# A change to a kernel

A Trainium2 kernel in Tile for eight cores. Each change is traced through the code before it is run; then its result is given, and at the end why.

## The inputs

From the reference program:

~~~python
kernel_name = 'mk_adj_preln_d2_adj_r2_2b9f6e'
~~~

The reference program's inputs, by name, type and shape, before any split over the cores:

~~~text
x: bfloat16 [3327, 256]
adj: bfloat16 [3327, 3327]
L0_gnn_W_sa: bfloat16 [256, 256]
L0_gnn_a_sa: bfloat16 [1, 512]
L0_gnn_W_gcnb: bfloat16 [256, 256]
L0_gnn_b_gcnb: bfloat16 [256]
L0_gnn_Wa: bfloat16 [1, 512]
L0_gnn_ba: bfloat16 [1]
L0_gnn_Wb: bfloat16 [1, 512]
L0_gnn_bb: bfloat16 [1]
L1_gnn_W: bfloat16 [256, 256]
L1_gnn_b: bfloat16 [256]
~~~

## The kernel

This version passes the check below.

~~~python
from contextlib import ExitStack
from concourse import mybir
import concourse.bass as bass
from concourse.libnrt import PhysicalAddress
from concourse.masks import make_identity
from concourse.replica_groups import get_dma_mask_from_physical, logical_to_physical_core_id
BF = mybir.dt.bfloat16
F32 = mybir.dt.float32
U16 = mybir.dt.uint16
ALU = mybir.AluOpType
ACT = mybir.ActivationFunctionType
N = 3327
D = 256
R = 416
HX = 262
CH = [(0, 128), (128, 128), (256, 128), (384, 32)]
H1 = 256
W2 = R - H1
EPS = 1e-5
BIG = 32768.0
def input_shard_spec():
    return {}
def kernel(tc, ins, outs):
    with tc.sbuf_pool(name="sb", bufs=1) as sb, tc.psum_pool(name="ps", bufs=1) as ps, tc.manual_schedule():
        def group(name, w):
            return [sb.tile([128, 8, w], BF, name=f"{name}{c}", tag=f"{name}{c}") for c in range(3)] + [
                sb.tile([128, 2, w], BF, name=f"{name}3", tag=f"{name}3")]
        hg, h2g = group("hg", HX), group("h2g", D)
        og = [sb.tile([n, 8, D], BF, name=f"og{c}", tag=f"og{c}") for c, (o, n) in enumerate(CH)]
        with ExitStack() as stack:
            pid = body(tc, ins, outs, sb, ps, stack, hg, h2g, og)
        out = outs[0]
        sp, act = tc.nc.sync, tc.nc.scalar
        with tc.If(pid == 0):
            for c, (o, n) in enumerate(CH):
                sp.dma_start(out=out[0:7 * R, :].rearrange("(r l) f -> l r f", l=R)[o:o + n], in_=og[c][:, 0:7, :])
                act.dma_start(out=out[2911 + o:2911 + o + n, :], in_=og[c][:, 7, :])
def to_rank0(tc, cc, dsts, srcs, sems, done):
    for arm in tc.SwitchCoreId([mybir.EngineType.Pool], n=512):
        rank = arm.logical % 8
        target = logical_to_physical_core_id(arm.logical - rank, arm.node_id_4)
        pa = PhysicalAddress.from_phys(target, node_id=arm.node_id_4)
        mask = get_dma_mask_from_physical(int(arm) % 128, target)
        for dst, src, sem in zip(dsts, srcs, sems):
            cc.remote_dma(dst[:, rank, :], src, remote_sem=sem, local_sem=done, pid=pa.pnc, routing_id=pa.rid,
                          dma_engine_mask=mask)
        if rank == 0:
            inc = sum(bin(get_dma_mask_from_physical(logical_to_physical_core_id(arm.logical + r, arm.node_id_4),
                                                     target)).count("1") for r in range(8))
            for dst, sem in zip(dsts, sems):
                cc.wait_inc(sem, inc, acquire=[dst[:]])
        cc.wait_inc(done, bin(mask).count("1") * len(srcs), acquire_for_writing=srcs, block_collective=True)
def body(tc, ins, outs, sb, ps, stack, hg, h2g, og):
    nc = tc.nc
    x, adj = ins["x"], ins["adj"]
    pe, dve, act, pool, sp = nc.tensor, nc.vector, nc.scalar, nc.gpsimd, nc.sync
    def S(shape, dt, name, tag=None):
        return sb.tile(shape, dt, name=name, tag=tag or name)
    def P(shape, dt, tag, bufs=1):
        return ps.tile(shape, dt, name=f"p_{tag}", tag=tag, bufs=bufs)
    def TR(shape, dt=F32):
        return P(shape, dt, "tr", 3)
    pid = sp.partition_id()
    base = nc.s_assert_within(sp.snap(pid * R - (pid + 1) // 8), 0, N - R,
                               skip_runtime_bounds_check_because="pid is in range(8)")
    rows = S([12, 128], BF, "rows")
    act.dma_start(out=rows[0:4, :], in_=ins["L0_gnn_a_sa"][0, :].rearrange("(q p) -> q p", p=128))
    wsa = S([128, 2, D], BF, "wsa")
    act.dma_start(out=wsa[:], in_=ins["L0_gnn_W_sa"].rearrange("(k p) o -> p k o", p=128))
    act.dma_start(out=rows[4:8, :], in_=ins["L0_gnn_Wa"][0, :].rearrange("(q p) -> q p", p=128))
    act.dma_start(out=rows[8:12, :], in_=ins["L0_gnn_Wb"][0, :].rearrange("(q p) -> q p", p=128))
    dum = S([1, 1], F32, "dum")
    dve.memset(dum[:], 0.0)
    act.activation(dum[:], dum[:], ACT.Exp)
    xo = S([128, 4, D], BF, "xo")
    sp.dma_start(out=xo[:, 0, :], in_=x[bass.ds(base, 128), :])
    sp.dma_start(out=xo[:, 1:3, :], in_=x[bass.ds(base + 128, 256), :].rearrange("(c p) f -> p c f", p=128))
    sp.dma_start(out=xo[:32, 3, :], in_=x[bass.ds(base + 384, 32), :])
    A = [S([104, 4, 832], BF, f"A{b}") for b in range(4)]
    pool.memset(A[3][:, :, R:R + 1], 0.0)
    def load_adj(b):
        segs = [(0, 832 * b, 832)] if b < 3 else [(0, 2496, 416), (417, 2912, 415)]
        for o, s, n in segs:
            sp.dma_start(out=A[b][:, :, o:o + n],
                         in_=adj[bass.ds(base, R), s:s + n].rearrange("(c p) f -> p c f", p=104))
    load_adj(0)
    load_adj(1)
    wb = S([128, 2, 258], BF, "wb")
    brow = S([128, 258], BF, "brow")
    pool.memset(brow[:], 0.0)
    w1 = S([128, 2, D], BF, "w1")
    b1row = S([128, D], BF, "b1row")
    pool.memset(b1row[:], 0.0)
    def late_loads():
        load_adj(2)
        load_adj(3)
        sp.dma_start(out=wb[:, :, 0:D], in_=ins["L0_gnn_W_gcnb"].rearrange("(k p) o -> p k o", p=128))
        sp.dma_start(out=brow[0:1, 0:D], in_=ins["L0_gnn_b_gcnb"][:].rearrange("(a f) -> a f", a=1))
        sp.dma_start(out=brow[0:1, D:D + 1], in_=ins["L0_gnn_ba"][:].rearrange("(a f) -> a f", a=1))
        sp.dma_start(out=brow[0:1, D + 1:D + 2], in_=ins["L0_gnn_bb"][:].rearrange("(a f) -> a f", a=1))
        sp.dma_start(out=w1[:], in_=ins["L1_gnn_W"].rearrange("(k p) o -> p k o", p=128))
        sp.dma_start(out=b1row[0:1, :], in_=ins["L1_gnn_b"][:].rearrange("(a f) -> a f", a=1))
    zz = S([128, 512], BF, "zz")
    pool.memset(zz[:], 0.0)
    ident = S([128, 128], BF, "ident")
    make_identity(nc, ident[:])
    identf = S([128, 128], F32, "identf")
    make_identity(nc, identf[:])
    ones = S([128, 128], BF, "ones")
    pool.memset(ones[:], 1.0)
    onesf = S([128, 1], F32, "onesf")
    pool.memset(onesf[:], 1.0)
    mhalf = S([128, 4], F32, "mhalf")
    pool.memset(mhalf[:], -0.5)
    one_row = S([128, 128], BF, "one_row")
    pool.memset(one_row[:], 0.0)
    pool.memset(one_row[0:1, :], 1.0)
    hx = S([128, 4, HX], BF, "hx")
    pool.memset(hx[:, :, D:D + 2], 1.0)
    cc = stack.enter_context(
        tc.collective(replica_groups=[list(range(8))], shared_outs=[t[:] for t in hg + h2g + og], sems=13))
    def zero_bank(t):
        pe.matmul(t, zz[:, 0:128], zz[:], start=True, stop=False, skip_group_check=True)
    bank = {}
    for t in ("A1", "A2", "E2"):
        bank[t] = P([128, 512], F32, t)
    def warm(n):
        for _ in range(n):
            pe.matmul(bank["E2"][:], zz[:, 0:128], zz[:], start=False, stop=False, skip_group_check=True)
    zero_bank(bank["E2"][:])
    warm(1)
    rt = TR([128, 12], BF)
    pe.transpose(rt[:], rows[:], ident[:12, :12])
    rc = S([128, 12], BF, "rc")
    dve.tensor_copy(rc[:], rt[:])
    wT = S([128, 2, D], BF, "wT")
    wtp = TR([128, 2, D], BF)
    for oc in range(2):
        for k in range(2):
            pe.transpose(wtp[:, oc, k * 128:(k + 1) * 128], wsa[:, k, oc * 128:(oc + 1) * 128], ident[:])
    dve.tensor_copy(wT[:], wtp[:])
    abc = S([128, 4, 128], BF, "abc")
    act.copy(abc[:], rc[:, 0:4].unsqueeze(2).to_broadcast([128, 4, 128]))
    vps = TR([128, 2, D])
    for s in range(2):
        for oc in range(2):
            pe.matmul(vps[:, s, :], abc[:, 2 * s + oc, :], wT[:, oc, :], start=(oc == 0), stop=(oc == 1))
    for t in ("A1", "A2"):
        zero_bank(bank[t][:])
    warm(4)
    vbc = S([128, 2, D], F32, "vbc")
    act.copy(vbc[:], vps[:])
    xn = S([128, 4, D], F32, "xn")
    scr = S([128, D], F32, "scr")
    st = S([128, 4, 6], F32, "st")
    mv = S([128, 4, 2], F32, "mv")
    dve.memset(mv[:], 1.0)
    rstd = S([128, 4], F32, "rstd")
    nmr = S([128, 4], F32, "nmr")
    sl = S([128, 4], F32, "sl")
    dve.memset(sl[:], 0.0)
    sr = S([128, 4], F32, "sr")
    ve = S([128, 4], F32, "ve")
    def stats(cs):
        bstats(cs)
        astats(cs)
    def bstats(cs):
        for c in cs:
            n = CH[c][1]
            dve.bn_stats(st[:n, c, :], xo[:n, c, :])
    def astats(cs):
        for c in cs:
            n = CH[c][1]
            dve.bn_aggr(mv[:n, c, :], st[:n, c, :])
        lo, hi = cs[0], cs[-1] + 1
        dve.tensor_scalar(ve[:, lo:hi], mv[:, lo:hi, 1], EPS, None, op0=ALU.add)
        pool.tensor_tensor(rstd[:, lo:hi], ve[:, lo:hi], mhalf[:, lo:hi], op=ALU.pow)
    def shift(lo, hi):
        dve.scalar_tensor_tensor(nmr[:, lo:hi], mv[:, lo:hi, 0], -1.0, rstd[:, lo:hi], op0=ALU.mult, op1=ALU.mult)
    def normed(c, eng):
        n = CH[c][1]
        cs = slice(c, c + 1)
        eng.tensor_scalar(xn[:n, c, :], xo[:n, c, :], rstd[:n, cs], nmr[:n, cs], op0=ALU.mult, op1=ALU.add)
    def relu1(c):
        n = CH[c][1]
        cs = slice(c, c + 1)
        act.activation(hx[:n, c, 0:D], xo[:n, c, :], ACT.Relu, bias=nmr[:n, cs], scale=rstd[:n, cs])
    def right_score(c):
        n = CH[c][1]
        cs = slice(c, c + 1)
        dve.scalar_tensor_tensor(scr[:n, :], xn[:n, c, :], 0.0, vbc[:n, 1, :], op0=ALU.max, op1=ALU.mult,
                                 accum_out=sr[:n, cs])
    def right_score_out(c):
        n = CH[c][1]
        cs = slice(c, c + 1)
        dve.tensor_scalar(hx[:n, c, D + 2:D + 4].bitcast(F32), sr[:n, cs], -0.99, None, op0=ALU.mult)
        act.activation(hx[:n, c, D + 4:D + 6].bitcast(F32), sr[:n, cs], ACT.Exp, scale=-0.01)
    def left_score(c):
        n = CH[c][1]
        dve.scalar_tensor_tensor(scr[:n, :], xn[:n, c, :], 0.0, vbc[:n, 0, :], op0=ALU.max, op1=ALU.mult,
                                 accum_out=sl[:n, c:c + 1])
    def bcast(cc, dst, src, c, sem):
        if c < 3:
            inc = cc.remote_dma_broadcast_einops(dst[c][:].bitcast(U16), src[:, c, :].bitcast(U16), remote_sem=sem,
                                                 repeat="R p f -> S p R f")
        else:
            inc = cc.remote_dma_broadcast_einops(dst[3][:].bitcast(U16).rearrange("p t f -> p (t f)"),
                                                 src[:32, 3, :].bitcast(U16),
                                                 remote_sem=sem, repeat="R (t p) f -> S (R p) (t f)",
                                                 sizes=dict(t=2))
        cc.wait_inc(sem, inc, acquire=[dst[c][:]])
    sems = cc.sems
    wg = S([128, 2, 2], BF, "wg")
    def gate_weights():
        dve.tensor_copy(wb[:, :, D], rc[:, 4:6])
        dve.tensor_copy(wb[:, :, D + 1], rc[:, 8:10])
        dve.tensor_copy(wg[:, :, 0], rc[:, 6:8])
        dve.tensor_copy(wg[:, :, 1], rc[:, 10:12])
    prs = {}
    for b in range(4):
        for c in range(3):
            prs[(b, c)] = [(2 * b, c), (2 * b + 1, c)]
    prs[(None, 3)] = [(0, 3), (1, 3)]
    Ar = S([104, 4, 2, 8, 16], BF, "Ar")
    def gather_rem(b):
        src = A[b][:].rearrange("i c (r l) -> i c r l", l=R)
        for t in range(2):
            lo = 384 + 16 * t
            pool.tensor_copy(Ar[:, :, t, 2 * b:2 * b + 2, :], src[:, :, :, lo:lo + 16])
    adjT, mT = {}, {}
    seq = [(b, c) for c in range(3) for b in range(2)] + [(b, c) for b in (2, 3) for c in range(3)] + [(None, 3)]
    tps = {}
    def transp(p):
        key = seq[p]
        b = key[0]
        tp = TR([128, 2, 512], BF)
        for k, (r, c) in enumerate(prs[key]):
            for ci in range(4):
                if c < 3:
                    off = (r % 2) * R + c * 128
                    src = A[b][:, ci, off:off + 128]
                else:
                    src = Ar[:, ci, r, :, :].rearrange("i r l -> i (r l)")
                pe.transpose(tp[:, k, ci * 104:(ci + 1) * 104], src, ident[:104, :104])
        tps[p] = tp
    def evac(p, eng):
        at = S([128, 2, R], BF, f"adjT{p}")
        if eng is act:
            act.copy(at[:], tps[p][:, :, 0:R])
        else:
            dve.tensor_copy(at[:], tps[p][:, :, 0:R])
        adjT[seq[p]] = at
    def mask(p):
        mt = S([128, 2, R], BF, f"mT{p}")
        dve.tensor_scalar(mt[:], adjT[seq[p]][:], 0.0, -BIG, op0=ALU.is_equal, op1=ALU.mult)
        mT[seq[p]] = mt
    cu = S([128, 4], F32, "cu")
    sln = S([128, R], F32, "sln")
    def left_rows():
        slp = P([128, 512], F32, "E10")
        for c, (o, n) in enumerate(CH):
            pe.matmul(slp[:, o:o + n], sl[:n, c:c + 1].to_broadcast([n, 128]), identf[:n, :n], start=True, stop=True)
        act.mul(sln[:], slp[:, 0:R], -0.99)
        act.activation(cu[:], sl[:], ACT.Exp, scale=0.01)
    hT = S([128, 2, R], BF, "hT")
    def own_hT():
        tp = TR([128, 2, 512], BF)
        for d in range(2):
            for c, (o, n) in enumerate(CH):
                pe.transpose(tp[:, d, o:o + n], hx[:n, c, d * 128:(d + 1) * 128], ident[:n, :n])
        act.copy(hT[:], tp[:, :, 0:R])
    after_sends = S([32, 1], F32, "after_sends")
    stats([0])
    stats([1, 2])
    transp(0)
    transp(2)
    shift(0, 1)
    normed(0, dve)
    relu1(0)
    stats([3])
    right_score(0)
    right_score_out(0)
    shift(1, 3)
    bcast(cc, hg, hx, 0, sems[0])
    normed(1, pool)
    relu1(1)
    evac(0, act)
    left_score(0)
    shift(3, 4)
    right_score(1)
    normed(2, pool)
    right_score_out(1)
    relu1(2)
    bcast(cc, hg, hx, 1, sems[1])
    transp(4)
    warm(2)
    left_score(1)
    normed(3, pool)
    right_score(2)
    evac(2, act)
    right_score_out(2)
    relu1(3)
    bcast(cc, hg, hx, 2, sems[2])
    left_score(2)
    right_score(3)
    left_score(3)
    right_score_out(3)
    bcast(cc, hg, hx, 3, sems[3])
    sp.dma_start(out=after_sends[:], in_=hx[0:32, 3, D + 4:D + 6].bitcast(F32))
    late_loads()
    transp(1)
    warm(2)
    evac(1, dve)
    left_rows()
    evac(4, act)
    mask(0)
    transp(3)
    warm(2)
    gather_rem(0)
    mask(1)
    gather_rem(1)
    evac(3, dve)
    hv = [S([128, 8, 258], BF, f"hv{c}") for c in range(3)] + [S([128, 2, 258], BF, "hv3")]
    A1 = bank["A1"][:].rearrange("p (d n) -> p d n", d=2)
    A2 = bank["A2"][:, 0:2 * W2].rearrange("p (d n) -> p d n", d=2)
    E1 = [P([128, 512], F32, f"E1{c}") for c in range(2)]
    E2 = bank["E2"][:, 0:2 * W2].rearrange("p (d n) -> p d n", d=2)
    T2 = bank["A2"][:, 2 * W2:3 * W2]
    e1, e2 = {}, {}
    ws = {}
    NF = 8
    ef = {}
    def scores(s, lo, n):
        key = seq[s]
        w = sb.tile([128, 2, R], F32, name="w", tag="w", bufs=3)[:, :, 0:n]
        for k, (r, c) in enumerate(prs[key]):
            dve.scalar_tensor_tensor(w[:, k, :], sln[:, lo:lo + n], hg[c][:, r, D + 2:D + 4].bitcast(F32),
                                     mT[key][:, k, lo:lo + n], op0=ALU.add, op1=ALU.min)
        ws[(s, lo)] = w
    def scores1(s):
        scores(s, 0, R if s < NF else H1)
    def weights1(s):
        if s < NF:
            if s % 4 == 0:
                ef[s // 4] = S([128, 4, 2, R], BF, f"ef{s // 4}", f"A{s // 4}")
            e = ef[s // 4][:, s % 4, :, :]
            act.activation(e, ws[(s, 0)], ACT.Exp)
            e1[s], e2[s] = e[:, :, 0:H1], e[:, :, H1:R]
        else:
            e = sb.tile([128, 2, H1], BF, name="e1", tag="e1", bufs=4)
            act.activation(e[:], ws[(s, 0)], ACT.Exp)
            e1[s] = e
    def weights2(s):
        e = sb.tile([128, 2, W2], BF, name="e2", tag="e2", bufs=5)
        act.activation(e[:], ws[(s, H1)], ACT.Exp)
        e2[s] = e
    def values(s):
        for r, c in prs[seq[s]]:
            pool.tensor_scalar(hv[c][:, r, :], hg[c][:, r, 0:258], hg[c][:, r, D + 4:D + 6].bitcast(F32), 1.0,
                               op0=ALU.mult, op1=ALU.mult)
    def agg_a(s, dst, lo, n):
        key = seq[s]
        for k, (r, c) in enumerate(prs[key]):
            for d in range(2):
                pe.matmul(dst[:, d, :], hg[c][:, r, d * 128:(d + 1) * 128], adjT[key][:, k, lo:lo + n],
                          start=False, stop=False, skip_group_check=True)
    def agg_e1(s):
        for k, (r, c) in enumerate(prs[seq[s]]):
            for i in range(2):
                pe.matmul(E1[i][:, 0:258], e1[s][:, k, i * 128:(i + 1) * 128], hv[c][:, r, :],
                          start=(s == 0 and k == 0), stop=(s == 12 and k == 1))
    def agg_e2(s):
        for k, (r, c) in enumerate(prs[seq[s]]):
            for d in range(2):
                pe.matmul(E2[:, d, :], hv[c][:, r, d * 128:(d + 1) * 128], e2[s][:, k, :],
                          start=False, stop=False, skip_group_check=True)
    def sum_e2(ss):
        g = 0
        for s in ss:
            for k, (r, c) in enumerate(prs[seq[s]]):
                pe.matmul(T2[32 * g:32 * g + 1, :], hv[c][:, r, D:D + 1], e2[s][:, k, :],
                          start=False, stop=False, skip_group_check=True, tile_position=(0, 32 * g))
                g += 1
    AT = S([128, 2, R], BF, "AT")
    x05 = S([128, 4, D], F32, "x05")
    t1 = S([128, 4, D], F32, "t1")
    g = S([128, 4, 2], F32, "g")
    pool.memset(g[:], 0.5)
    ET = S([128, 2, R], BF, "ET")
    x1 = S([128, 4, D], F32, "x1")
    y = S([128, 4, D], F32, "y")
    h2 = S([128, 4, D], BF, "h2")
    st2 = S([128, 4, 6], F32, "st2")
    mv2 = S([128, 4, 2], F32, "mv2")
    pool.memset(mv2[:], 1.0)
    rs2 = S([128, 4], F32, "rs2")
    ca = S([128, 4], F32, "ca")
    gate_weights()
    def gcn_branch(c):
        o, n = CH[c]
        xb = TR([128, 258])
        for d in range(2):
            pe.matmul(xb[:n, :], AT[:, d, o:o + n], wb[:, d, :], start=(d == 0), stop=False, skip_group_check=True)
        pe.matmul(xb[:n, :], one_row[:, :n], brow[:], start=False, stop=False, skip_group_check=True)
        for d in range(2):
            pe.matmul(xb[:n, D:D + 2], hT[:, d, o:o + n], wg[:, d, :], start=False, stop=(d == 1),
                      skip_group_check=True)
        act.activation(g[:n, c, :], xb[:n, D:D + 2], ACT.Tanh, scale=0.5)
        dve.tensor_scalar(g[:n, c, :], g[:n, c, :], 0.5, 0.5, op0=ALU.mult, op1=ALU.add)
        dve.tensor_scalar(t1[:n, c, :], xb[:n, 0:D], g[:n, c, 1:2], None, op0=ALU.mult)
    def gate(lo, hi, total):
        dve.scalar_tensor_tensor(ca[:, lo:hi], cu[:, lo:hi], EPS, total, op0=ALU.mult, op1=ALU.add)
        dve.reciprocal(ca[:, lo:hi], ca[:, lo:hi])
        dve.tensor_tensor(ca[:, lo:hi], g[:, lo:hi, 0], ca[:, lo:hi], op=ALU.mult)
    def attn_branch(c):
        o, n = CH[c]
        cs = slice(c, c + 1)
        xa = TR([128, D])
        for d in range(2):
            pe.matmul(xa[:n, :], ET[:, d, o:o + n], wsa[:, d, :], start=(d == 0), stop=(d == 1))
        dve.scalar_tensor_tensor(y[:n, c, :], xa[:n, :], ca[:n, cs], t1[:n, c, :], op0=ALU.mult, op1=ALU.add)
        act.activation(y[:n, c, :], y[:n, c, :], ACT.Tanh, scale=0.5)
    def residual(c):
        n = CH[c][1]
        dve.scalar_tensor_tensor(x1[:n, c, :], y[:n, c, :], 0.5, x05[:n, c, :], op0=ALU.mult, op1=ALU.add)
        dve.bn_stats(st2[:n, c, :], x1[:n, c, :])
    def norm2(lo, hi):
        for c in range(lo, hi):
            n = CH[c][1]
            dve.bn_aggr(mv2[:n, c, :], st2[:n, c, :])
        dve.tensor_scalar(ve[:, lo:hi], mv2[:, lo:hi, 1], EPS, None, op0=ALU.add)
        pool.tensor_tensor(rs2[:, lo:hi], ve[:, lo:hi], mhalf[:, lo:hi], op=ALU.pow)
        for c in range(lo, hi):
            n = CH[c][1]
            dve.tensor_scalar(y[:n, c, :], x1[:n, c, :], mv2[:n, c, 0:1], 0.0, op0=ALU.subtract, op1=ALU.max)
    def norm2_apply(lo, hi):
        for c in range(lo, hi):
            n = CH[c][1]
            act.mul(h2[:n, c, :], y[:n, c, :], rs2[:n, c:c + 1])
            bcast(cc, h2g, h2, c, sems[4 + c])
    LAG = 3
    late_t = {3: 6, 4: 7, 5: 8, 6: 9, 7: 10, 8: 11, 9: 12}
    for s in range(13):
        scores1(s)
        if s == 0:
            transp(5)
            evac(5, act)
        if s + 2 < 13:
            mask(s + 2)
        if s in (5, 8):
            gather_rem(2 if s == 5 else 3)
        values(s)
        agg_a(s, A1, 0, H1)
        if s in late_t:
            transp(late_t[s])
        if s == 12:
            act.copy(AT[:, :, 0:H1], A1)
        if s >= 1:
            weights1(s - 1)
        if s in late_t:
            evac(late_t[s], act)
        if s == 2:
            own_hT()
        if s >= LAG:
            agg_e1(s - LAG)
    msum = [S([128, 2, R], BF, f"msum{i}") for i in range(3)]
    def mask_sum(acc, eng, terms):
        first, second = (mT[seq[i]] for i in terms[:2])
        eng.tensor_tensor(msum[acc][:], first[:], second[:], op=ALU.add)
        for i in terms[2:]:
            mask_add(acc, i, eng)
    def mask_add(acc, i, eng=dve):
        eng.tensor_tensor(msum[acc][:], msum[acc][:], mT[seq[i]][:], op=ALU.add)
    mask_sum(1, dve, (5, 6))
    mask_sum(2, dve, (7, 8))
    mask_add(1, 9)
    mask_add(2, 10)
    weights1(12)
    agg_e1(10)
    agg_a(0, A2, H1, W2)
    gcn_branch(0)
    agg_e1(11)
    gcn_branch(1)
    agg_a(1, A2, H1, W2)
    agg_e1(12)
    pool.tensor_scalar(x05[:, 0:2, :], xo[:, 0:2, :], 0.5, 1.0, op0=ALU.add, op1=ALU.mult)
    t2s = S([128, 256], F32, "t2s")
    pool.memset(t2s[:], 1.0)
    pool.tensor_scalar(x05[:, 2:3, :], xo[:, 2:3, :], 0.5, 1.0, op0=ALU.add, op1=ALU.mult)
    pool.tensor_scalar(x05[:32, 3:4, :], xo[:32, 3:4, :], 0.5, 1.0, op0=ALU.add, op1=ALU.mult)
    mask_sum(0, pool, (0, 1, 2, 3, 4))
    esb = S([128, 2, D], BF, "esb")
    act.copy(esb[:, 0, :], E1[0][:, 0:D])
    act.copy(esb[:, 1, :], E1[1][:, 0:D])
    for c in range(2):
        gate(c, c + 1, E1[c][:, D:D + 1])
    for c in range(2):
        for s in range(2 + 3 * c, 5 + c):
            agg_a(s, A2, H1, W2)
        tp = TR([128, 2, 128], BF)
        for d in range(2):
            pe.transpose(tp[:, d, :], esb[:, c, d * 128:(d + 1) * 128], ident[:])
        if c == 0:
            act.copy(ET[:, :, 0:128], tp[:])
        else:
            dve.tensor_copy(ET[:, :, 128:256], tp[:])
    scores(8, H1, W2)
    for s in range(6, 8):
        agg_a(s, A2, H1, W2)
    attn_branch(0)
    attn_branch(1)
    weights2(8)
    for s in range(8, 13):
        agg_a(s, A2, H1, W2)
    act.copy(AT[:, :, H1:R], A2)
    residual(0)
    residual(1)
    norm2(0, 2)
    scores(9, H1, W2)
    scores(10, H1, W2)
    weights2(9)
    for s in range(0, 4):
        agg_e2(s)
    norm2_apply(0, 2)
    weights2(10)
    scores(11, H1, W2)
    scores(12, H1, W2)
    weights2(11)
    weights2(12)
    mask_add(1, 11)
    for s in range(4, 13):
        agg_e2(s)
        if s == 7:
            gcn_branch(2)
            gcn_branch(3)
        if s == 10:
            for q in range(0, 13, 2):
                sum_e2(range(q, min(q + 2, 13)))
    dve.tensor_copy(t2s[:, 0:W2], T2)
    act.copy(ET[:, :, H1:R], E2)
    mask_add(2, 12)
    CT = S([128, 2, R], BF, "CT")
    ob = S([128, 4, D], BF, "ob")
    PART = [(0, 128), (128, 256), (256, R)]
    Cb = [P([128, 512], F32, t) for t in ("A1", "E10", "E11")]
    C = [Cb[i][:, 0:2 * (hi - lo)].rearrange("p (d n) -> p d n", d=2) for i, (lo, hi) in enumerate(PART)]
    seq2 = [(b, c) for c in range(3) for b in range(4)] + [(None, 3)]
    def agg2(parts, lo_s, hi_s):
        for s in range(lo_s, hi_s):
            for k, (r, c) in enumerate(prs[seq2[s]]):
                for d in range(2):
                    for i in parts:
                        lo, hi = PART[i]
                        pe.matmul(C[i][:, d, :], h2g[c][:, r, d * 128:(d + 1) * 128], adjT[seq2[s]][:, k, lo:hi],
                                  start=(s == 0 and k == 0 and d == 0), stop=False, skip_group_check=True)
    def own2(c):
        o, n = CH[c]
        i = min(c, 2)
        for d in range(2):
            pe.matmul(C[i][:, d, o - PART[i][0]:o - PART[i][0] + n], h2[:n, c, d * 128:(d + 1) * 128],
                      dg[:n, o:o + n], start=False, stop=False, skip_group_check=True)
    tcol = TR([128, 2])
    for i in range(2):
        pe.matmul(tcol[:, i:i + 1], t2s[:, i * 128:(i + 1) * 128], onesf[:], start=True, stop=True)
    gate(2, 4, tcol[:])
    agg2([0, 1], 0, 1)
    attn_branch(2)
    attn_branch(3)
    residual(2)
    norm2(2, 3)
    residual(3)
    norm2(3, 4)
    agg2([0, 1], 1, 8)
    norm2_apply(2, 3)
    norm2_apply(3, 4)
    who = nc.partition_id(engines=[mybir.EngineType.SP, mybir.EngineType.Activation])
    deg = S([128, R], F32, "deg")
    dinv = S([128, R], F32, "dinv")
    dg = S([128, R], BF, "dg")
    degp = TR([128, R])
    dve.tensor_tensor(msum[1][:], msum[1][:], msum[2][:], op=ALU.add)
    for m in range(2):
        for k in range(2):
            pe.matmul(degp[:], ones[:], msum[m][:, k, :], start=(m == 0 and k == 0), stop=(m == 1 and k == 1))
    dve.tensor_scalar(deg[:], degp[:], 1.0 / BIG, 26.0 * 128.0, op0=ALU.mult, op1=ALU.add)
    dve.tensor_scalar(deg[:], deg[:], 1.0, None, op0=ALU.max)
    dve.scalar_tensor_tensor(dg[:, 0:384].rearrange("p (c n) -> p c n", c=3),
                             deg[:, 0:384].rearrange("p (c n) -> p c n", c=3), 1.0,
                             ident[:].unsqueeze(1).to_broadcast([128, 3, 128]), op0=ALU.add, op1=ALU.mult)
    dve.scalar_tensor_tensor(dg[:32, 384:R], deg[:32, 384:R], 1.0, ident[:32, :32], op0=ALU.add, op1=ALU.mult)
    dve.reciprocal(dinv[:], deg[:])
    agg2([2], 0, 8)
    def finish(i):
        lo, hi = PART[i]
        dve.tensor_tensor(CT[:, :, lo:hi], C[i], dinv[:, lo:hi].unsqueeze(1).to_broadcast([128, 2, hi - lo]),
                          op=ALU.mult)
    zps = {}
    def bias(c):
        n = CH[c][1]
        zps[c] = TR([128, D])
        pe.matmul(zps[c][:n, :], one_row[:, :n], b1row[:], start=True, stop=False)
    def outputs(c):
        o, n = CH[c]
        zp = zps[c]
        for d in range(2):
            pe.matmul(zp[:n, :], CT[:, d, o:o + n], w1[:, d, :], start=False, stop=(d == 1))
        dve.scalar_tensor_tensor(ob[:n, c, :], zp[:n, :], 0.0, x1[:n, c, :], op0=ALU.max, op1=ALU.add)
    agg2([0], 8, 12)
    own2(0)
    agg2([0], 12, 13)
    finish(0)
    bias(0)
    agg2([1], 8, 11)
    outputs(0)
    own2(1)
    agg2([1], 11, 13)
    finish(1)
    bias(1)
    agg2([2], 8, 10)
    outputs(1)
    bias(2)
    bias(3)
    own2(2)
    own2(3)
    agg2([2], 10, 13)
    finish(2)
    outputs(2)
    outputs(3)
    to_rank0(tc, cc, og, [ob[:n, c, :] for c, (o, n) in enumerate(CH)], sems[8:12], sems[12])
    return who
~~~

## The check

Each version is built for the chip and then run in the instruction-level simulator with its race detector on. The run must end, and the outputs must be finite and agree with the reference within bounds. A version can fail by a data race, a semaphore race, a deadlock, NaN or inf, wrong values, a read of memory that it has not written, or a refusal by the build. The simulator fills memory that was never written with NaN and refuses most reads of bytes that still belong to an earlier tile. Tile gives a tile its slot at its first write; tiles of one tag take their slots in the order in which the code first writes them, while other ready work may be reordered; a deadlock over slots is found when the kernel is built.

## Change 1, to the kernel above

~~~diff
--- before.py
+++ after.py
@@ -63,12 +63,11 @@
     pid = sp.partition_id()
     base = nc.s_assert_within(sp.snap(pid * R - (pid + 1) // 8), 0, N - R,
                                skip_runtime_bounds_check_because="pid is in range(8)")
-    rows = S([12, 128], BF, "rows")
-    act.dma_start(out=rows[0:4, :], in_=ins["L0_gnn_a_sa"][0, :].rearrange("(q p) -> q p", p=128))
+    rows = S([4, 128], BF, "rows")
+    act.dma_start(out=rows[:], in_=ins["L0_gnn_a_sa"][0, :].rearrange("(q p) -> q p", p=128))
     wsa = S([128, 2, D], BF, "wsa")
     act.dma_start(out=wsa[:], in_=ins["L0_gnn_W_sa"].rearrange("(k p) o -> p k o", p=128))
-    act.dma_start(out=rows[4:8, :], in_=ins["L0_gnn_Wa"][0, :].rearrange("(q p) -> q p", p=128))
-    act.dma_start(out=rows[8:12, :], in_=ins["L0_gnn_Wb"][0, :].rearrange("(q p) -> q p", p=128))
+    grows = S([8, 128], BF, "grows")
     dum = S([1, 1], F32, "dum")
     dve.memset(dum[:], 0.0)
     act.activation(dum[:], dum[:], ACT.Exp)
@@ -94,6 +93,8 @@
     def late_loads():
         load_adj(2)
         load_adj(3)
+        sp.dma_start(out=grows[0:4, :], in_=ins["L0_gnn_Wa"][0, :].rearrange("(q p) -> q p", p=128))
+        sp.dma_start(out=grows[4:8, :], in_=ins["L0_gnn_Wb"][0, :].rearrange("(q p) -> q p", p=128))
         sp.dma_start(out=wb[:, :, 0:D], in_=ins["L0_gnn_W_gcnb"].rearrange("(k p) o -> p k o", p=128))
         sp.dma_start(out=brow[0:1, 0:D], in_=ins["L0_gnn_b_gcnb"][:].rearrange("(a f) -> a f", a=1))
         sp.dma_start(out=brow[0:1, D:D + 1], in_=ins["L0_gnn_ba"][:].rearrange("(a f) -> a f", a=1))
@@ -129,76 +130,56 @@
             pe.matmul(bank["E2"][:], zz[:, 0:128], zz[:], start=False, stop=False, skip_group_check=True)
     zero_bank(bank["E2"][:])
     warm(1)
-    rt = TR([128, 12], BF)
-    pe.transpose(rt[:], rows[:], ident[:12, :12])
-    rc = S([128, 12], BF, "rc")
+    rt = TR([128, 4], BF)
+    pe.transpose(rt[:], rows[:], ident[:4, :4])
+    rc = S([128, 4], BF, "rc")
     dve.tensor_copy(rc[:], rt[:])
     wT = S([128, 2, D], BF, "wT")
     wtp = TR([128, 2, D], BF)
     for oc in range(2):
         for k in range(2):
             pe.transpose(wtp[:, oc, k * 128:(k + 1) * 128], wsa[:, k, oc * 128:(oc + 1) * 128], ident[:])
-    dve.tensor_copy(wT[:], wtp[:])
-    abc = S([128, 4, 128], BF, "abc")
-    act.copy(abc[:], rc[:, 0:4].unsqueeze(2).to_broadcast([128, 4, 128]))
     vps = TR([128, 2, D])
-    for s in range(2):
-        for oc in range(2):
-            pe.matmul(vps[:, s, :], abc[:, 2 * s + oc, :], wT[:, oc, :], start=(oc == 0), stop=(oc == 1))
-    for t in ("A1", "A2"):
-        zero_bank(bank[t][:])
-    warm(4)
     vbc = S([128, 2, D], F32, "vbc")
-    act.copy(vbc[:], vps[:])
-    xn = S([128, 4, D], F32, "xn")
+    vsum = S([128, 2], F32, "vsum")
     scr = S([128, D], F32, "scr")
     st = S([128, 4, 6], F32, "st")
     mv = S([128, 4, 2], F32, "mv")
     dve.memset(mv[:], 1.0)
     rstd = S([128, 4], F32, "rstd")
     nmr = S([128, 4], F32, "nmr")
-    sl = S([128, 4], F32, "sl")
-    dve.memset(sl[:], 0.0)
-    sr = S([128, 4], F32, "sr")
+    acc = S([128, 2, 4], F32, "acc")
+    dve.memset(acc[:], 0.0)
+    mvs = S([128, 2, 4], F32, "mvs")
+    slq = S([128, 4], F32, "slq")
     ve = S([128, 4], F32, "ve")
-    def stats(cs):
-        bstats(cs)
-        astats(cs)
-    def bstats(cs):
-        for c in cs:
-            n = CH[c][1]
-            dve.bn_stats(st[:n, c, :], xo[:n, c, :])
-    def astats(cs):
-        for c in cs:
+    def bstats(c):
+        n = CH[c][1]
+        dve.bn_stats(st[:n, c, :], xo[:n, c, :])
+    def astats(lo, hi):
+        for c in range(lo, hi):
             n = CH[c][1]
             dve.bn_aggr(mv[:n, c, :], st[:n, c, :])
-        lo, hi = cs[0], cs[-1] + 1
         dve.tensor_scalar(ve[:, lo:hi], mv[:, lo:hi, 1], EPS, None, op0=ALU.add)
         pool.tensor_tensor(rstd[:, lo:hi], ve[:, lo:hi], mhalf[:, lo:hi], op=ALU.pow)
     def shift(lo, hi):
         dve.scalar_tensor_tensor(nmr[:, lo:hi], mv[:, lo:hi, 0], -1.0, rstd[:, lo:hi], op0=ALU.mult, op1=ALU.mult)
-    def normed(c, eng):
-        n = CH[c][1]
-        cs = slice(c, c + 1)
-        eng.tensor_scalar(xn[:n, c, :], xo[:n, c, :], rstd[:n, cs], nmr[:n, cs], op0=ALU.mult, op1=ALU.add)
     def relu1(c):
         n = CH[c][1]
         cs = slice(c, c + 1)
         act.activation(hx[:n, c, 0:D], xo[:n, c, :], ACT.Relu, bias=nmr[:n, cs], scale=rstd[:n, cs])
-    def right_score(c):
+    def dots(s, c):
         n = CH[c][1]
-        cs = slice(c, c + 1)
-        dve.scalar_tensor_tensor(scr[:n, :], xn[:n, c, :], 0.0, vbc[:n, 1, :], op0=ALU.max, op1=ALU.mult,
-                                 accum_out=sr[:n, cs])
-    def right_score_out(c):
-        n = CH[c][1]
-        cs = slice(c, c + 1)
-        dve.tensor_scalar(hx[:n, c, D + 2:D + 4].bitcast(F32), sr[:n, cs], -0.99, None, op0=ALU.mult)
-        act.activation(hx[:n, c, D + 4:D + 6].bitcast(F32), sr[:n, cs], ACT.Exp, scale=-0.01)
-    def left_score(c):
-        n = CH[c][1]
-        dve.scalar_tensor_tensor(scr[:n, :], xn[:n, c, :], 0.0, vbc[:n, 0, :], op0=ALU.max, op1=ALU.mult,
-                                 accum_out=sl[:n, c:c + 1])
+        dve.scalar_tensor_tensor(scr[:n, :], xo[:n, c, :], mv[:n, c, 0:1], vbc[:n, s, :], op0=ALU.max, op1=ALU.mult,
+                                 accum_out=acc[:n, s, c:c + 1])
+    def scaled(s, lo, hi, dst):
+        dve.scalar_tensor_tensor(mvs[:, s, lo:hi], mv[:, lo:hi, 0], vsum[:, s:s + 1], acc[:, s, lo:hi],
+                                 op0=ALU.mult, op1=ALU.subtract)
+        dve.scalar_tensor_tensor(dst, mvs[:, s, lo:hi], 0.99, rstd[:, lo:hi], op0=ALU.mult, op1=ALU.mult)
+    def right_scores(lo, hi):
+        hf = hx[:, lo:hi, D + 2:D + 6].bitcast(F32)
+        scaled(1, lo, hi, hf[:, :, 0])
+        act.activation(hf[:, :, 1], hf[:, :, 0], ACT.Exp, scale=0.01 / 0.99)
     def bcast(cc, dst, src, c, sem):
         if c < 3:
             inc = cc.remote_dma_broadcast_einops(dst[c][:].bitcast(U16), src[:, c, :].bitcast(U16), remote_sem=sem,
@@ -212,10 +193,12 @@
     sems = cc.sems
     wg = S([128, 2, 2], BF, "wg")
     def gate_weights():
-        dve.tensor_copy(wb[:, :, D], rc[:, 4:6])
-        dve.tensor_copy(wb[:, :, D + 1], rc[:, 8:10])
-        dve.tensor_copy(wg[:, :, 0], rc[:, 6:8])
-        dve.tensor_copy(wg[:, :, 1], rc[:, 10:12])
+        rg = TR([128, 8], BF)
+        pe.transpose(rg[:], grows[:], ident[:8, :8])
+        dve.tensor_copy(wb[:, :, D], rg[:, 0:2])
+        dve.tensor_copy(wb[:, :, D + 1], rg[:, 4:6])
+        dve.tensor_copy(wg[:, :, 0], rg[:, 2:4])
+        dve.tensor_copy(wg[:, :, 1], rg[:, 6:8])
     prs = {}
     for b in range(4):
         for c in range(3):
@@ -259,9 +242,9 @@
     def left_rows():
         slp = P([128, 512], F32, "E10")
         for c, (o, n) in enumerate(CH):
-            pe.matmul(slp[:, o:o + n], sl[:n, c:c + 1].to_broadcast([n, 128]), identf[:n, :n], start=True, stop=True)
-        act.mul(sln[:], slp[:, 0:R], -0.99)
-        act.activation(cu[:], sl[:], ACT.Exp, scale=0.01)
+            pe.matmul(slp[:, o:o + n], slq[:n, c:c + 1].to_broadcast([n, 128]), identf[:n, :n], start=True, stop=True)
+        act.copy(sln[:], slp[:, 0:R])
+        act.activation(cu[:], slq[:], ACT.Exp, scale=-0.01 / 0.99)
     hT = S([128, 2, R], BF, "hT")
     def own_hT():
         tp = TR([128, 2, 512], BF)
@@ -270,56 +253,59 @@
                 pe.transpose(tp[:, d, o:o + n], hx[:n, c, d * 128:(d + 1) * 128], ident[:n, :n])
         act.copy(hT[:], tp[:, :, 0:R])
     after_sends = S([32, 1], F32, "after_sends")
-    stats([0])
-    stats([1, 2])
+    bstats(0)
+    dve.tensor_copy(wT[:], wtp[:])
+    for s in (1, 0):
+        for oc in range(2):
+            q = 2 * s + oc
+            pe.matmul(vps[:, s, :], rc[:, q:q + 1].to_broadcast([128, 128]), wT[:, oc, :],
+                      start=(oc == 0), stop=(oc == 1))
+    for t in ("A1", "A2"):
+        zero_bank(bank[t][:])
+    warm(4)
+    astats(0, 1)
+    act.activation(vbc[:, 1, :], vps[:, 1, :], ACT.Identity, accum_out=vsum[:, 1:2])
+    act.activation(vbc[:, 0, :], vps[:, 0, :], ACT.Identity, accum_out=vsum[:, 0:1])
+    for c in range(1, 4):
+        bstats(c)
+    astats(1, 4)
     transp(0)
     transp(2)
     shift(0, 1)
-    normed(0, dve)
     relu1(0)
-    stats([3])
-    right_score(0)
-    right_score_out(0)
-    shift(1, 3)
+    dots(1, 0)
+    right_scores(0, 1)
     bcast(cc, hg, hx, 0, sems[0])
-    normed(1, pool)
+    shift(1, 4)
     relu1(1)
-    evac(0, act)
-    left_score(0)
-    shift(3, 4)
-    right_score(1)
-    normed(2, pool)
-    right_score_out(1)
-    relu1(2)
+    for c in range(1, 4):
+        dots(1, c)
+    right_scores(1, 4)
     bcast(cc, hg, hx, 1, sems[1])
     transp(4)
     warm(2)
-    left_score(1)
-    normed(3, pool)
-    right_score(2)
+    relu1(2)
+    bcast(cc, hg, hx, 2, sems[2])
+    relu1(3)
+    bcast(cc, hg, hx, 3, sems[3])
+    sp.dma_start(out=after_sends[:], in_=hx[0:32, 3, 0:2].bitcast(F32))
+    late_loads()
+    for c in range(4):
+        dots(0, c)
+    scaled(0, 0, 4, slq[:])
+    evac(0, act)
     evac(2, act)
-    right_score_out(2)
-    relu1(3)
-    bcast(cc, hg, hx, 2, sems[2])
-    left_score(2)
-    right_score(3)
-    left_score(3)
-    right_score_out(3)
-    bcast(cc, hg, hx, 3, sems[3])
-    sp.dma_start(out=after_sends[:], in_=hx[0:32, 3, D + 4:D + 6].bitcast(F32))
-    late_loads()
     transp(1)
+    left_rows()
+    transp(3)
     warm(2)
     evac(1, dve)
-    left_rows()
+    mask(0)
     evac(4, act)
-    mask(0)
-    transp(3)
-    warm(2)
+    mask(1)
     gather_rem(0)
-    mask(1)
+    evac(3, dve)
     gather_rem(1)
-    evac(3, dve)
     hv = [S([128, 8, 258], BF, f"hv{c}") for c in range(3)] + [S([128, 2, 258], BF, "hv3")]
     A1 = bank["A1"][:].rearrange("p (d n) -> p d n", d=2)
     A2 = bank["A2"][:, 0:2 * W2].rearrange("p (d n) -> p d n", d=2)
@@ -395,7 +381,6 @@
     pool.memset(mv2[:], 1.0)
     rs2 = S([128, 4], F32, "rs2")
     ca = S([128, 4], F32, "ca")
-    gate_weights()
     def gcn_branch(c):
         o, n = CH[c]
         xb = TR([128, 258])
@@ -439,16 +424,18 @@
             act.mul(h2[:n, c, :], y[:n, c, :], rs2[:n, c:c + 1])
             bcast(cc, h2g, h2, c, sems[4 + c])
     LAG = 3
-    late_t = {3: 6, 4: 7, 5: 8, 6: 9, 7: 10, 8: 11, 9: 12}
+    late_t = {4: 6, 5: 7, 6: 8, 7: 9, 8: 10, 9: 11, 10: 12}
     for s in range(13):
         scores1(s)
         if s == 0:
             transp(5)
             evac(5, act)
-        if s + 2 < 13:
+        if s < 4:
             mask(s + 2)
-        if s in (5, 8):
-            gather_rem(2 if s == 5 else 3)
+        elif 4 < s < 12:
+            mask(s + 1)
+        if s in (6, 8):
+            gather_rem(2 if s == 6 else 3)
         values(s)
         agg_a(s, A1, 0, H1)
         if s in late_t:
@@ -463,6 +450,7 @@
             own_hT()
         if s >= LAG:
             agg_e1(s - LAG)
+    gate_weights()
     msum = [S([128, 2, R], BF, f"msum{i}") for i in range(3)]
     def mask_sum(acc, eng, terms):
         first, second = (mT[seq[i]] for i in terms[:2])
@@ -541,8 +529,8 @@
     mask_add(2, 12)
     CT = S([128, 2, R], BF, "CT")
     ob = S([128, 4, D], BF, "ob")
-    PART = [(0, 128), (128, 256), (256, R)]
-    Cb = [P([128, 512], F32, t) for t in ("A1", "E10", "E11")]
+    PART = [(0, 128), (128, 256), (256, 384), (384, R)]
+    Cb = [P([128, 512], F32, t) for t in ("A1", "E10", "E11", "A2")]
     C = [Cb[i][:, 0:2 * (hi - lo)].rearrange("p (d n) -> p d n", d=2) for i, (lo, hi) in enumerate(PART)]
     seq2 = [(b, c) for c in range(3) for b in range(4)] + [(None, 3)]
     def agg2(parts, lo_s, hi_s):
@@ -555,7 +543,7 @@
                                   start=(s == 0 and k == 0 and d == 0), stop=False, skip_group_check=True)
     def own2(c):
         o, n = CH[c]
-        i = min(c, 2)
+        i = c
         for d in range(2):
             pe.matmul(C[i][:, d, o - PART[i][0]:o - PART[i][0] + n], h2[:n, c, d * 128:(d + 1) * 128],
                       dg[:n, o:o + n], start=False, stop=False, skip_group_check=True)
@@ -616,14 +604,16 @@
     agg2([1], 11, 13)
     finish(1)
     bias(1)
-    agg2([2], 8, 10)
+    agg2([2], 8, 11)
     outputs(1)
     bias(2)
+    own2(2)
+    agg2([2], 11, 13)
+    finish(2)
     bias(3)
-    own2(2)
+    agg2([3], 0, 13)
     own2(3)
-    agg2([2], 10, 13)
-    finish(2)
+    finish(3)
     outputs(2)
     outputs(3)
     to_rank0(tc, cc, og, [ob[:n, c, :] for c, (o, n) in enumerate(CH)], sems[8:12], sems[12])
~~~

### Trace

1. Hunks in order.
- `rows` shrinks to [4,128]; the Wa/Wb rows go to a new SBUF tile `grows` [8,128], loaded in `late_loads` on SP.
- `rt`/`rc` become 4 wide. `abc` is gone, and the `vps` matmuls move later with `rc[:, q:q+1].to_broadcast([128, 128])` as stationary.
- `xn`, `sl`, `sr`, `normed` and the score functions go. `acc`, `mvs`, `vsum`, `slq`, `dots`, `scaled` and `right_scores` come.
- `gate_weights` takes a `tr` PSUM tile and moves behind the 13-trip loop.
- `left_rows` reads `slq`.
- The opening schedule is rewritten: `wT` copy, zeroing of A1/A2, evacuations, masks, `after_sends` source.
- `late_t`, mask and `gather_rem` trips shift.
- `PART` gains a fourth part; `Cb` gains tag A2; `own2` and the tail follow.

2. Is `grows` complete, with the right columns? Wa fills rows 0:4 and Wb rows 4:8, so `rg` columns 0:4 are Wa's quarters and 4:8 Wb's. The old `rc` 4:6, 8:10, 6:8, 10:12 become `rg` 0:2, 4:6, 2:4, 6:8. The mapping agrees. The transpose is [8,128] against `ident[:8, :8]`, bf16 out with an even count of 8. `wb[:, :, D]` is written before `gcn_branch(0)`, its first reader.

3. Does any removed name survive? `left_rows` now uses `slq[:n, c:c + 1]` and `slq[:]`; `cu` uses `slq`. `xn`, `sr`, `abc`, `normed` and `stats` have no later use. `mask_sum(acc, ...)` has `acc` as its own parameter and indexes `msum`, so the new tile name does not collide.

4. Is the new algebra right? `dots` gives acc = sum(max(x, mean)·v). `scaled` gives (mean·vsum − acc)·0.99·rstd. Since max(x, mean) − mean = relu(x − mean), this is −0.99·rstd·sum(relu(x − mean)·v), the old `sr * -0.99`. The exponential then has 0.01/0.99 times −0.99·sr = −0.01·sr, as before. On the left, `sln` copies −0.99·sl and `cu` = exp(0.01·sl). `vsum[:, s:s + 1]` sums the same fp32 `vbc` values, and cancellation stays in fp32.

5. Are unused lanes of chunk 3 finite? `right_scores(1, 4)` spans 128 partitions. `mv` was memset to 1.0 and `acc` to 0.0 over their full extent, `ve` and `rstd` are computed on all lanes, and `vsum` has 128 rows. Lanes 32 to 127 therefore get finite values, and `slq[:]` is whole before `cu` reads it.

6. Is the float view legal? Columns 258:262 start at byte 516, and a row of 262 bf16 is 524 bytes; both are multiples of 4. `hf` is [128, n, 2], and `hf[:, :, 0]` is [128, n], matching `mv[:, lo:hi, 0]`.

7. Are all `hx` bytes written before each send? Chunk 0: `relu1(0)`, `right_scores(0, 1)`, the pool memset. Chunk 1: `relu1(1)` and `right_scores(1, 4)`. Chunks 2 and 3 have `relu1` before their `bcast`. The later wide score write touches chunks 1:4 only, never chunk 0 in flight. `after_sends` reads `hx[0:32, 3, 0:2]`, written by `relu1(3)`.

8. Does `vps` hold in its bank? It is 2·256·4 = 2048 bytes. s=1 runs start then stop; s=0's start then clears the bank's bits but, per the Trainium skill's PSUM page, not the data. s=1 is finished, so nothing is lost. The ACT reads come after all four matmuls in the code, and Tile serializes same-bank accesses from two engines. A zero-step stationary operand lies inside the Trainium skill's TensorE range for the fast-weight-load column step.

9. Does `accum_out` on Identity start from zero? The Trainium skill says results are added along the free dim into the engine's accumulator; it does not say how it is reset. `vsum` has no memset, and two such activations run in sequence. The usual meaning is one sum per instruction; the printed lines cannot settle more, so this remains a residual doubt.

10. `tr` slots, 3: first writes run rt, wtp, vps, tp0, tp2, tp4, tp1, tp3, tp5. tp0 needs `rc`'s copy, tp2 the `wT` copy, tp4 the two `vbc` reads; all precede. tp1 needs `evac(0)` and tp3 `evac(2)`, both ahead of `transp(1)` and dependent only on earlier PE work. tp5 needs the first of `evac(1)`, `evac(4)` and `evac(3)` to finish; all three precede it. On ACT, the `sln` copy waits on `left_rows`, which stands behind tp1 on PE and is freed by `evac(0)`, already earlier on ACT. No cycle.

11. Loop trips. Masks 0 and 1 precede it. s=0..3 make masks 2..5, s=4 none, s=5..11 masks 6..12. s=4 evacuates 6, s=5 masks 6, s=6 scores 6. Last: s=10 evacuates 12, s=11 masks 12, s=12 scores and aggregates 12. `gather_rem(2)` at s=6 and `gather_rem(3)` at s=8 precede `transp(12)` at s=10. `ef[0]` on tag A0 comes at s=1, after `transp(4)` and `gather_rem(0)`; `ef[1]` on A1 at s=5, after `transp(5)` and `gather_rem(1)`. `rg` follows tp12 and needs `evac(10)`, done at s=8.

12. Is reusing tag A2 safe? Old readers are `act.copy(AT[:, :, H1:R], A2)` and `dve.tensor_copy(t2s[:, 0:W2], T2)`, both far ahead of `agg2([3], 0, 13)`, the new tile's first write. PE waits there on finished work.

13. Tail indices. `PART[3]` = (384, 416), so `C[3]` is [128, 2, 32]; `own2(3)` writes columns 0:32 and `own2(2)` 0:128. Part 2 runs 0:8, 8:11, 11:13, part 3 0:13, each once. In part 3, s=0, d=0 starts and clears bits; d=1 finds them clear and overwrites. `finish(2)` and `finish(3)` fill CT 256:416 before `outputs(2)` and `outputs(3)`. `bias(3)` takes the slot freed by `outputs(0)`.

14. Forecast: no fault was found on the printed lines. The riskiest new access is `vsum`, first read in `scaled(1, 0, 1, ...)`; it is closed by `accum_out=vsum[:, 1:2]`, subject to the doubt in step 9. Slots, masks and PSUM reuse all close, so the version should pass.

Verdict before the run: it passes the check (chance of passing: 82 in 100).

### Result

The version passed the check.

## Why change 1 passed

A near version read memory that it had not written, or went out of bounds:

~~~text
concourse.bass_interp.WorkerFailure: Worker process crashed during simulation: 1 (exit code 1), 2 (exit code 1), 3 (exit code 1), 4 (exit code 1), 5 (exit code 1), 6 (exit code 1), 7 (exit code 1), 8 (exit code 1)
Worker 1 raised RuntimeError: Attempt to read data for sbuf tensor wT_176 (id: 40) accessed memory that's uninitialized
(The other workers' errors are in this exception's `raised`, and on stderr.)
~~~

From that version to this one:

~~~diff
--- before.py
+++ after.py
@@ -141,12 +141,4 @@
             pe.transpose(wtp[:, oc, k * 128:(k + 1) * 128], wsa[:, k, oc * 128:(oc + 1) * 128], ident[:])
     vps = TR([128, 2, D])
-    for s in (1, 0):
-        for oc in range(2):
-            q = 2 * s + oc
-            pe.matmul(vps[:, s, :], rc[:, q:q + 1].to_broadcast([128, 128]), wT[:, oc, :],
-                      start=(oc == 0), stop=(oc == 1))
-    for t in ("A1", "A2"):
-        zero_bank(bank[t][:])
-    warm(4)
     vbc = S([128, 2, D], F32, "vbc")
     vsum = S([128, 2], F32, "vsum")
@@ -264,4 +256,12 @@
     bstats(0)
     dve.tensor_copy(wT[:], wtp[:])
+    for s in (1, 0):
+        for oc in range(2):
+            q = 2 * s + oc
+            pe.matmul(vps[:, s, :], rc[:, q:q + 1].to_broadcast([128, 128]), wT[:, oc, :],
+                      start=(oc == 0), stop=(oc == 1))
+    for t in ("A1", "A2"):
+        zero_bank(bank[t][:])
+    warm(4)
     astats(0, 1)
     act.activation(vbc[:, 1, :], vps[:, 1, :], ACT.Identity, accum_out=vsum[:, 1:2])
~~~

The place most likely to break is `wT`. The change takes `dve.tensor_copy(wT[:], wtp[:])` out of the set-up block and puts it after `bstats(0)`. `wT` has no other writer, and the four `vps` matmuls read `wT[:, oc, :]`. The version passes because those matmuls also moved and stand just below the copy, so the read has an earlier write to depend on.

The near version kept the copy after `bstats(0)` but left the matmul loop directly after `vps = TR([128, 2, D])`. The loop therefore read `wT` before any line wrote it, and dependencies follow the order in which the code writes instructions, so a later copy cannot supply an earlier read. Its message names the tensor, `sbuf tensor wT_176`, and says "uninitialized". It does not name the instruction; the reader is a `vps` matmul, since no other code reads `wT`. The two versions differ only in where the loop, the A1/A2 zeroing and `warm(4)` stand.

The deciding rule, that a matmul's read of its operands needs an earlier write of those bytes, comes from the stated check and the message. In the kernel before the change the copy stood right after the transposes, ahead of the loop. On a chip the near version would likely compute `vps` from whatever bytes that SBUF space held (not run).

The trace in hindsight. The forecast was right. The trace recorded in step 1 that the `vps` matmuls "move later", and in step 10 that the `wT` copy precedes the reuse of its PSUM slot. It never asked who writes `wT` before the matmuls read it, which is the risk the near version fell to; step 8 checked the output bank, its ACT readers and the stationary operand, but not `wT`, the moving operand. The pass settles step 9's open doubt on `vsum` for the simulator only: the Identity sums agree closely enough there, and the chip's accumulator reset stays open. The slot order in step 10, the masks in step 11 and the parts in step 13 recount correctly.

To carry over. When a copy that is a tile's only writer is moved down a hand-ordered schedule, find every reader of that tile and check that each one still stands below the copy in code order.
